# Attention-phase weight install moved from the Vector to the Scalar engine, top-k level loop unrolled by five, and last-expert scatter and accumulate reordered

A Trainium2 kernel in raw Bass, reviewed for correctness before it was run.

## The reference

~~~python
import numpy as np
import jax
import jax.numpy as jnp
def _softmax(x, axis=-1):
    return jax.nn.softmax(x, axis=axis)
def _gelu(x):
    return jax.nn.gelu(x, approximate=True)
def _silu(x):
    return jax.nn.silu(x)
def _sigmoid(x):
    return jax.nn.sigmoid(x)
def _layernorm(x, axis=-1, eps=1e-05):
    m = jnp.mean(x, axis=axis, keepdims=True)
    v = jnp.var(x, axis=axis, keepdims=True)
    return (x - m) / jnp.sqrt(v + eps)
def _scatter_add(tgt, idx, src, axis=0):
    return tgt.at[idx].add(src)
def _segment_sum(src, seg, n):
    return jax.ops.segment_sum(src, seg, n)
kernel_name = 'mk_seq_postln_d1_jaxref_r8_26aad3'
def setup_inputs(seed: int=0):
    np.random.seed(seed)
    _w = jnp.asarray
    def _L0_attn_setup():
        import jax, jax.numpy as jnp
        import numpy as np
        import math
        NUM_HEADS = 8
        D_HEAD = 128
        DEPTH = 1
        LAMBDA_INIT = 0.8 - 0.6 * math.exp(-0.3 * DEPTH)
        EPS = 1e-05
        key = jax.random.key(seed)
        ks = jax.random.split(key, 10)
        B, N, D = (2, 256, 128)
        s = 0.02
        return {'X': jax.random.normal(ks[0], (B, N, D), jnp.float32), 'Wq': jax.random.normal(ks[1], (2 * D_HEAD * NUM_HEADS, D), jnp.float32) * s, 'Wk': jax.random.normal(ks[2], (2 * D_HEAD * NUM_HEADS, D), jnp.float32) * s, 'Wv': jax.random.normal(ks[3], (2 * D_HEAD * NUM_HEADS, D), jnp.float32) * s, 'Wo': jax.random.normal(ks[4], (D, 2 * D_HEAD * NUM_HEADS), jnp.float32) * s, 'lambda_q1': jax.random.normal(ks[5], (NUM_HEADS, D_HEAD), jnp.float32) * 0.1, 'lambda_k1': jax.random.normal(ks[6], (NUM_HEADS, D_HEAD), jnp.float32) * 0.1, 'lambda_q2': jax.random.normal(ks[7], (NUM_HEADS, D_HEAD), jnp.float32) * 0.1, 'lambda_k2': jax.random.normal(ks[8], (NUM_HEADS, D_HEAD), jnp.float32) * 0.1, 'rms_scale': jnp.ones((2 * D_HEAD,), jnp.float32)}
    _L0_attn_in = _L0_attn_setup()
    def _L0_ffn_setup():
        import jax, jax.numpy as jnp
        import numpy as np
        NUM_EXPERTS = 8
        EXPERT_CAPACITY = 2.0
        key = jax.random.key(seed)
        k1, k2, k3, k4 = jax.random.split(key, 4)
        B, T, C, H, E = (4, 512, 128, 512, NUM_EXPERTS)
        x = jax.random.normal(k1, (B, T, C), jnp.float32)
        gate_w = jax.random.normal(k2, (C, E), jnp.float32) * 0.02
        w1 = jax.random.normal(k3, (E, C, H), jnp.float32) * 0.02
        w2 = jax.random.normal(k4, (E, H, C), jnp.float32) * 0.02
        return {'x': x, 'gate_w': gate_w, 'w1': w1, 'w2': w2}
    _L0_ffn_in = _L0_ffn_setup()
    _d = {'L0_attn_X': _L0_attn_in['X'], 'L0_attn_Wq': _L0_attn_in['Wq'], 'L0_attn_Wk': _L0_attn_in['Wk'], 'L0_attn_Wv': _L0_attn_in['Wv'], 'L0_attn_Wo': _L0_attn_in['Wo'], 'L0_attn_lambda_q1': _L0_attn_in['lambda_q1'], 'L0_attn_lambda_k1': _L0_attn_in['lambda_k1'], 'L0_attn_lambda_q2': _L0_attn_in['lambda_q2'], 'L0_attn_lambda_k2': _L0_attn_in['lambda_k2'], 'L0_attn_rms_scale': _L0_attn_in['rms_scale'], 'L0_ffn_gate_w': _L0_ffn_in['gate_w'], 'L0_ffn_w1': _L0_ffn_in['w1'], 'L0_ffn_w2': _L0_ffn_in['w2']}
    _x0 = _d['L0_attn_X']
    _d['L0_attn_X'] = jax.random.normal(jax.random.fold_in(jax.random.key(seed), 1), (2, 1024, 128), dtype=_x0.dtype)
    del _x0
    return _d
def reference(L0_attn_X, L0_attn_Wq, L0_attn_Wk, L0_attn_Wv, L0_attn_Wo, L0_attn_lambda_q1, L0_attn_lambda_k1, L0_attn_lambda_q2, L0_attn_lambda_k2, L0_attn_rms_scale, L0_ffn_gate_w, L0_ffn_w1, L0_ffn_w2):
    def _L0_attn_ref(X, Wq, Wk, Wv, Wo, lambda_q1, lambda_k1, lambda_q2, lambda_k2, rms_scale):
        import jax, jax.numpy as jnp
        import numpy as np
        import math
        NUM_HEADS = 8
        D_HEAD = 128
        DEPTH = 1
        LAMBDA_INIT = 0.8 - 0.6 * math.exp(-0.3 * DEPTH)
        EPS = 1e-05
        B, N, D = X.shape
        H, dh = (NUM_HEADS, D_HEAD)
        def proj(W):
            y = jnp.einsum('bnd,ed->bne', X, W)
            return y.reshape(B, N, H, 2 * dh).transpose(0, 2, 1, 3)
        Q = proj(Wq)
        K = proj(Wk)
        V = proj(Wv)
        Q1, Q2 = (Q[..., :dh], Q[..., dh:])
        K1, K2 = (K[..., :dh], K[..., dh:])
        lam1 = jnp.exp(jnp.sum(lambda_q1 * lambda_k1, axis=-1))
        lam2 = jnp.exp(jnp.sum(lambda_q2 * lambda_k2, axis=-1))
        lam = (lam1 - lam2 + LAMBDA_INIT)[None, :, None, None]
        scaling = 1.0 / math.sqrt(dh)
        A1 = jnp.einsum('bhqd,bhkd->bhqk', Q1, K1) * scaling
        A2 = jnp.einsum('bhqd,bhkd->bhqk', Q2, K2) * scaling
        attn = jax.nn.softmax(A1, axis=-1) - lam * jax.nn.softmax(A2, axis=-1)
        O = jnp.einsum('bhqk,bhkd->bhqd', attn, V)
        rms = jnp.sqrt(jnp.mean(O * O, axis=-1, keepdims=True) + EPS)
        O = O / rms * rms_scale
        O = O * (1.0 - LAMBDA_INIT)
        O = O.transpose(0, 2, 1, 3).reshape(B, N, H * 2 * dh)
        return jnp.einsum('bne,de->bnd', O, Wo)
    def _L0_ffn_ref(x, gate_w, w1, w2):
        import jax, jax.numpy as jnp
        import numpy as np
        NUM_EXPERTS = 8
        EXPERT_CAPACITY = 2.0
        B, T, C = x.shape
        E = gate_w.shape[1]
        cap = int(EXPERT_CAPACITY * T / E)
        scores = jnp.einsum('BTC,CE->BTE', x, gate_w)
        probs = jax.nn.softmax(scores, axis=-1)
        probs_et = jnp.transpose(probs, (0, 2, 1))
        top_p, top_idx = jax.lax.top_k(probs_et, cap)
        xin = jnp.take_along_axis(x[:, None, :, :], top_idx[..., None], axis=2)
        h = jax.nn.gelu(jnp.einsum('BElC,ECH->BElH', xin, w1), approximate=False)
        y = jnp.einsum('BElH,EHC->BElC', h, w2)
        y = y * top_p[..., None]
        b_idx = jnp.arange(B)[:, None, None]
        out = jnp.zeros((B, T, C), x.dtype).at[b_idx, top_idx].add(y)
        return out
    x = L0_attn_X
    x = _layernorm(x + _L0_attn_ref(x, L0_attn_Wq, L0_attn_Wk, L0_attn_Wv, L0_attn_Wo, L0_attn_lambda_q1, L0_attn_lambda_k1, L0_attn_lambda_q2, L0_attn_lambda_k2, L0_attn_rms_scale), axis=-1)
    x = _layernorm(x + _L0_ffn_ref(x, L0_ffn_gate_w, L0_ffn_w1, L0_ffn_w2), axis=-1)
    return x
_drawn_inputs = setup_inputs
def setup_inputs(seed=0):
    import zlib
    import numpy as np
    out = dict(_drawn_inputs(seed))
    spreads = {'L0_attn_rms_scale': (1.0, 0.2)}
    factors = {'L0_attn_lambda_k2': 3.025, 'L0_ffn_gate_w': 5.373, 'L0_ffn_w1': 4.805, 'L0_ffn_w2': 4.739}
    for name, (base, spread) in spreads.items():
        noise = np.random.default_rng([zlib.crc32(name.encode()), seed]).standard_normal(out[name].shape)
        drawn = base * np.exp(spread * noise) if base else spread * noise
        out[name] = jnp.asarray(drawn.astype(out[name].dtype))
    for name, factor in factors.items():
        out[name] = (out[name] * factor).astype(out[name].dtype)
    return out
~~~

## The kernel before

This version passed the check below.

Parts that the change does not touch are left out, as marked.

~~~python
import concourse.bass as bass
from concourse import mybir
from contextlib import ExitStack
import math
F32 = mybir.dt.float32
F32R = mybir.dt.float32r
I32 = mybir.dt.int32
ALU = mybir.AluOpType
ACT = mybir.ActivationFunctionType
AX = mybir.AxisListType
def need(eng, sem, value):
    if isinstance(value, int) and value <= 0:
        return
    eng.wait_ge(sem, value)
def build(nc, X, Wq, Wk, Wv, Wo, lq1, lk1, lq2, lk2, rms_scale, gate_w, w1, w2, out):
    B, N, D = X.shape
    H, DH = lq1.shape
    DV = 2 * DH
    E = gate_w.shape[1]
    F = w1.shape[2]
    P = 128
    QT = N // P
    KT = N // P
    TPH = B * QT
    GT = 4
    GPH = TPH // GT
    NC = 512
    NCH = N // NC
    PER = KT // GT
    CAP = int(2.0 * N / E)
    LAMBDA_INIT = 0.8 - 0.6 * math.exp(-0.3)
    SCALE = 1.0 / math.sqrt(DH)
    EPS = 1e-5
    WWN = DV + D
    FT = F // P
    FD = FT // 2
    CT = CAP // P
    SL = B * CAP
    assert CAP % P == 0 and SL == NC
    R = B * E
    REP = P // R
    LB = REP.bit_length() - 1
    LEVELS = 30 // LB
    LAG_T = 1
    LAG_U = 6
    LAG_O = 10
    LAG_Y = 11
    AT_QB, AT_WT, AT_WP, AT_M, AT_QA = (1, 2), 4, 6, 9, (11, 13)
    AT_LN = (18, 19, 20, 21, 22)
    AT_WW = 10
    ctx = ExitStack()
    with ctx:
        def sb(name, shape, dt=F32):
            return ctx.enter_context(nc.sbuf_tensor(name, shape, dt))
        def ps(name, shape, dt=F32):
            return ctx.enter_context(nc.psum_tensor(name, shape, dt))
        def sem(name):
            return ctx.enter_context(nc.semaphore(name))
# ... lines 59 to 114 left out
        gat = at_hi[:, 0].rearrange("p k n -> p (k n)").rearrange("p (b t s) -> p b t s", b=B, s=CAP)
        sca = at_lo[:, 0].rearrange("p k n -> p (k n)").rearrange("p (b s t) -> p b s t", b=B, t=N)
        xs_hi, xs_lo = u_hi, u_lo
        gelu = attn[:, :, :].rearrange("p a (c n) -> p (a c) n", n=SL)
        g_hi = q_hi[:, 0].rearrange("p m (c n) -> p (m c) n", n=SL)
        g_lo = q_lo[:, 0].rearrange("p m (c n) -> p (m c) n", n=SL)
        yt = osq[:, :, :].rearrange("p a n -> p (a n)")
        y_hi = q_hi[:, 1, 0, 0:SL].rearrange("p (s d) -> p s d", d=D)
        y_lo = q_lo[:, 1, 0, 0:SL].rearrange("p (s d) -> p s d", d=D)
        prod = at32[:, 1, :].rearrange("p (a n) -> p a n", n=NC)
        weights = sb("weights", [P, B * N])
        slot_of = prob[:, 1].rearrange("p m n -> p (m n)")
        slot_row = sb("slot_row", [P, CAP])
        slot_col = sb("slot_col", [P, CT])
        slot_row_i = sb("slot_row_i", [P, CAP], I32)
        slot_col_i = sb("slot_col_i", [P, CT], I32)
        slot_tok = sb("slot_tok", [P, QT, R])
        slot_e = sb("slot_e", [P, QT, B])
        tick = sb("tick", [P, B])
# ... lines 134 to 152 left out
        w_dram = nc.dram_tensor("w_dram", (R, N), F32).ap()
        slot_dram = nc.dram_tensor("slot_dram", (R, N), F32).ap()
# ... lines 155 to 208 left out
        def o_bank(r, last):
            if not last or r < TPH - LAG_O:
                return o_ps[:, :]
            return ring[r % 4 // 2][:, (r % 2) * NC:(r % 2 + 1) * NC]
        def exists(h, r, first):
            return not (first and r < 0)
        block = ctx.enter_context(nc.Block())
        def heads(eng, slot):
            for i in range(TPH):
                slot(0, i, True, False, False)
            with eng.Fori(1, H - 1) as h:
                for i in range(TPH):
                    slot(h, i, False, False, False)
            for i in range(TPH):
                slot(H - 1, i, False, True, False)
            for i in range(TPH, TPH + LAG_Y):
                slot(H - 1, i, False, True, True)
        def experts(eng, step_of):
            step_of(0, True, False)
            step_of(1, False, False)
            with eng.Fori(2, E - 2) as e:
                step_of(e, False, False)
            step_of(E - 2, False, False)
            step_of(E - 1, False, False)
            step_of(E, False, True)
        def is_at(e, n):
            return isinstance(e, int) and e == n
        @block.sync
        def _(sp):
            for b in range(B):
                sp.dma_start(xres[:, b * QT:(b + 1) * QT, :],
                             X[b].rearrange("(t p) d -> p t d", p=P)).then_inc(x_in[b], 16)
            wq_v = Wq.rearrange("(h m e) d -> h e m d", m=2, e=P)
            wk_v = Wk.rearrange("(h m e) d -> h e m d", m=2, e=P)
            wv_v = Wv.rearrange("(h m e) d -> h e m d", m=2, e=P)
# ... lines 244 to 296 left out
            def next_weights(e):
                for b in range(B):
                    sp.wait_ge(prod_ready, NCH * (B * (e - 1) + b + 1))
                    load_row(weights, w_dram, e, b, w_in)
            for e in (1, 2):
# ... lines 302 to 318 left out
        def _(pool):
# ... lines 320 to 334 left out
            for b in range(B):
                pool.wait_ge(xk_hi_done, b + 1)
                s = slice(b * QT, (b + 1) * QT)
                pool.tensor_tensor(xk_lo[:, s, :], xres[:, s, :], xk_hi[:, s, :].bitcast(F32),
                                   ALU.subtract).then_inc(xk_split, 1)
            def slot(h, i, first, last, tail):
                t = TPH * h + i
                r = i - LAG_T
# ... lines 343 to 372 left out
                if exists(h, r, first) and r < (TPH - 1 if last else TPH):
                    tt = t - LAG_T
                    pool.wait_ge(at_hi_done, tt + 1)
                    pool.tensor_tensor(at_lo[:, g, :, c], src, at_hi[:, g, :, c].bitcast(F32),
                                       ALU.subtract).then_inc(at_split, 1)
                if tail and i == AT_LN[3]:
                    ln_factors(0)
            heads(pool, slot)
            pool.memset(grp[:, :], 1.0).then_inc(topk_const, 1)
            pool.memset(base[:, :], 0).then_inc(topk_const, 1)
            pool.memset(pw[:, :], float(2 ** (LB * (LEVELS - 1)))).then_inc(topk_const, 1)
            pool.iota(jcur[:, :], pattern=[[0, 1]], base=0, channel_multiplier=1).then_inc(topk_const, 1)
            by_group = grp[:, :].rearrange("p (g j) -> p g j", j=REP)
# ... lines 386 to 395 left out
            for b in range(B):
                s = slice(b * QT, (b + 1) * QT)
                pool.wait_ge(x1_hi_done, b + 1)
                pool.tensor_tensor(x1_lo[:, s, :], x1[:, s, :], x1_hi[:, s, :].bitcast(F32),
                                   ALU.subtract).then_inc(x1_split, 1)
            def w_lower(raw, hi, lo, hi_done, split, e):
                pool.wait_ge(hi_done, e + 1)
                pool.tensor_tensor(lo, raw.rearrange("p (f c) -> p f c", c=P), hi.bitcast(F32),
                                  ALU.subtract).then_inc(split, 1)
            w_lower(w1_raw, w1_hi, w1_lo, w1_hi_done, w1_split, 0)
            w_lower(w2_raw, w2_hi, w2_lo, w2_hi_done, w2_split, 0)
            def add_out(e):
                for k in range(B * NCH):
                    n = B * NCH * e + k
                    pool.wait_ge(prod_ready, n + 1)
                    c = slice(k * NC, (k + 1) * NC)
                    pool.tensor_tensor(acc_t[:, c], acc_t[:, c], prod[:, k % 2, :], ALU.add).then_inc(acc_added, 1)
            def ffn(e, first, tail):
                if not tail:
                    for f in range(FD, FT):
                        pool.wait_ge(g_hi_done, FT * e + f + 1)
                        pool.tensor_tensor(g_lo[:, f, :], gelu[:, f, :], g_hi[:, f, :].bitcast(F32),
                                           ALU.subtract).then_inc(g_split_p, 1)
                    if not is_at(e, E - 1):
                        w_lower(w1_raw, w1_hi, w1_lo, w1_hi_done, w1_split, e + 1)
                if not first:
                    add_out(e - 1)
                if not tail and not is_at(e, E - 1):
                    w_lower(w2_raw, w2_hi, w2_lo, w2_hi_done, w2_split, e + 1)
            experts(pool, ffn)
            for n in range(B, 2 * B):
                ln_factors(n)
        @block.scalar
        def _(act):
            for b in range(B):
                act.wait_ge(xt_ready, b + 1)
                act.activation(xt_hi[:, b * N:(b + 1) * N], ring[b][:, :], ACT.Copy).then_inc(xt_hi_done, 1)
            def q_round(h, which, maps=(0, 1)):
                for m in maps:
                    b = 1 if which == "b" else 0
                    for c in range(NCH):
                        cols = slice(c * NC, (c + 1) * NC)
                        act.wait_ge(q_ready, NCH * q_index(h, which, m) + c + 1)
                        act.activation(q_hi[:, b, m, cols], ring[m][:, cols], ACT.Copy).then_inc(q_hi_done, 1)
            def ln_squares(n):
                b = n % B
# ... lines 442 to 447 left out
            def slot(h, i, first, last, tail):
# ... lines 449 to 451 left out
                        q_round(h, "b", (m,))
                    if not last and i == AT_QA[m]:
                        q_round(h + 1, "a", (m,))
                r = i - LAG_O
                if r % GT == 0 and exists(h, r, first) and r < TPH:
                    g = GPH * h + r // GT
                    need(act, u_ready, g + 1)
                    need(act, o_ready, GT * g)
                    act.activation(u_hi[:, :], u_ps[:, :], ACT.Copy).then_inc(u_hi_done, 1)
                if not tail:
                    par = i % 2
                    for m in range(2):
                        need(act, negmax_ready, 2 * t + m + 1)
                        need(act, attn_ready, t - 1)
                        if m == 0:
                            need(act, s1sq_ready, t - TPH + 1)
                        sums = psum1[:, i:i + 1] if m == 0 else psum2[:, par:par + 1]
                        act.activation(prob[:, par, m, :], ring[m][:, :], ACT.Exp, bias=negmax[:, par, m:m + 1],
                                       accum_out=sums).then_inc(prob_ready, 1)
                q_rounds(0)
                r = i - LAG_T
                if exists(h, r, first) and r < TPH:
                    tt = t - LAG_T
                    act.wait_ge(t_ready, tt + 1)
                    need(act, at_split, tt - 1)
                    act.activation(at32[:, r % 2, :], t_ps[:, :], ACT.Copy).then_inc(t_copied, 1)
                q_rounds(1)
                r = i - LAG_O
                if exists(h, r, first) and r < TPH:
                    tt, par = t - LAG_O, r % 2
                    act.wait_ge(o_ready, tt + 1)
                    need(act, var_ready, tt - 1)
                    need(act, ssq_ready, tt - 1)
# ... lines 485 to 489 left out
            for b in range(B):
                if b > 0:
                    ln_squares(b)
                act.wait_ge(x1t_ready, b + 1)
                act.activation(acc_t[:, b * N:(b + 1) * N], x1t_ps[b][:, :], ACT.Copy).then_inc(x1t_copied, 1)
            for b in range(B):
                s = slice(b * QT, (b + 1) * QT)
                act.activation(x1_hi[:, s, :], x1[:, s, :], ACT.Copy).then_inc(x1_hi_done, 1)
            act.wait_ge(gate_step, 2)
            act.activation(pr[:, :, :], pr[:, :, :], ACT.Exp).then_inc(gate_exp, 1)
            act.activation(gelu_first[:, :], eps_c[:, :], ACT.Gelu).then_inc(ticked, 1)
            def w_round(raw, hi, came, used, hi_done, e):
                act.wait_ge(came, 16 * (e + 1))
                if not is_at(e, 0):
                    act.wait_ge(*used)
                act.activation(hi, raw.rearrange("p (f c) -> p f c", c=P), ACT.Copy).then_inc(hi_done, 1)
            def xs_copy(e):
                for part, (dst, src) in enumerate(((xs_hi, u_ps), (xs_lo, o_ps))):
                    act.wait_ge(xs_ready, 2 * (e + 1))
                    if part == 0 and not is_at(e, 0):
                        act.wait_ge(up_ready, FT * e)
                    act.activation(dst[:, :], src[:, :], ACT.Copy).then_inc(xs_copied, 1)
            w_round(w1_raw, w1_hi, w1_in, None, w1_hi_done, 0)
            w_round(w2_raw, w2_hi, w2_in, None, w2_hi_done, 0)
            xs_copy(0)
            def ffn(e, first, tail):
                if tail:
                    return
                for f in range(FT + 1):
                    if f < FT:
# ... lines 520 to 522 left out
                        else:
                            need(act, g_split_p, (FT - FD) * (e - 1) + f - FD + 1)
                        act.activation(gelu[:, f, :], ring[0][:, (f % 2) * SL:(f % 2 + 1) * SL],
                                       ACT.Gelu).then_inc(gelu_ready, 1)
                    if f > 0:
                        act.wait_ge(gelu_ready, FT * e + f)
                        need(act, down_ready, e)
                        act.activation(g_hi[:, f - 1, :], gelu[:, f - 1, :], ACT.Copy).then_inc(g_hi_done, 1)
                if not is_at(e, E - 1):
                    w_round(w1_raw, w1_hi, w1_in, (up_ready, FT * (e + 1)), w1_hi_done, e + 1)
                    xs_copy(e + 1)
                act.wait_ge(down_ready, e + 1)
                need(act, y_ready, e)
                act.activation(yt, t_ps[:, 0:SL], ACT.Copy).then_inc(yt_copied, 1)
                if not is_at(e, E - 1):
                    w_round(w2_raw, w2_hi, w2_in, (down_ready, e + 1), w2_hi_done, e + 1)
                act.wait_ge(y_ready, e + 1)
                need(act, out_ready, B * NCH * e)
                act.activation(y_hi, t_ps[:, NC:NC + SL].rearrange("p (s d) -> p s d", d=D),
                               ACT.Copy).then_inc(y_hi_done, 1)
            experts(act, ffn)
            for n in range(B, 2 * B):
                ln_squares(n)
        @block.vector
        def _(dve):
            for b in range(B):
                dve.wait_ge(x_in[b], 16)
                s = slice(b * QT, (b + 1) * QT)
                dve.tensor_copy(xk_hi[:, s, :], xres[:, s, :]).then_inc(xk_hi_done, 1)
            for b in range(B):
                c = slice(b * N, (b + 1) * N)
                dve.wait_ge(xt_hi_done, b + 1)
                dve.tensor_tensor(xt_lo[:, c], ring[b][:, :], xt_hi[:, c].bitcast(F32),
                                  ALU.subtract).then_inc(xt_split, 1)
            def m_parts(h):
                dve.wait_ge(m_ready, h + 1)
# ... lines 559 to 561 left out
                dve.scalar_tensor_tensor(out=m_lo[:, :, :], in0=src, scalar=SCALE, in1=m_hi[:, :, :].bitcast(F32),
                                         op0=ALU.mult, op1=ALU.subtract).then_inc(m_split, 1)
            def q_parts(h, which, maps=(0, 1)):
                for m in maps:
                    b = 1 if which == "b" else 0
                    for c in range(NCH):
                        cols = slice(c * NC, (c + 1) * NC)
                        dve.wait_ge(q_hi_done, NCH * q_index(h, which, m) + c + 1)
                        dve.tensor_tensor(q_lo[:, b, m, cols], ring[m][:, cols], q_hi[:, b, m, cols].bitcast(F32),
                                          ALU.subtract).then_inc(q_split, 1)
            def layer_norm(n):
                b = n % B
# ... lines 574 to 581 left out
                dve.wait_ge(ln_mean, n + 1)
                dve.tensor_tensor(rows_n, src, wide(stat[:, 3, s]), ALU.subtract).then_inc(ln_cent, 1)
            def layer_norm_sums(n):
                s = slice((n % B) * QT, (n % B + 1) * QT)
# ... lines 586 to 602 left out
            dve.wait_ge(lam_exp, 1)
            dve.tensor_tensor(lam_s[:, 0:1], lam_s[:, 3:4], lam_s[:, 2:3], ALU.subtract).then_inc(lam_sum, 1)
            dve.wait_ge(lam_sum, 3)
            dve.tensor_scalar(lam_s[:, 1:2], lam_s[:, 0:1], -LAMBDA_INIT, None, ALU.add).then_inc(lam_sum, 1)
# ... lines 607 to 609 left out
            def slot(h, i, first, last, tail):
                t = TPH * h + i
                par = i % 2
                def head_lambda():
                    need(dve, coef_ready, t)
                    dve.tensor_copy(neglam_h[:, :], neglam[:, bass.ds(h, 1)]).then_inc(lam_head, 1)
                if i == 0 and not first:
                    head_lambda()
                def row_max(m):
                    dve.wait_ge(scores_ready, 2 * t + m + 1)
                    need(dve, prob_ready, 2 * (t - 2) + m + 1)
                    dve.tensor_reduce(negmax[:, par, m:m + 1], ring[m][:, :], axis=AX.X, op=ALU.max,
                                      negate=True).then_inc(negmax_ready, 1)
                if not tail and i == AT_WW:
                    dve.wait_ge(wp_split, h + 1)
                    need(dve, o_ready, t - AT_WW)
                    dve.tensor_copy(ww_hi[:, :], wwn_hi[:, :].bitcast(F32)).then_inc(ww_installed, 1)
                    dve.tensor_copy(ww_lo[:, :], wwn_lo[:, :].bitcast(F32)).then_inc(ww_installed, 1)
                if not tail:
                    row_max(0)
                r = i - LAG_O
                if r % GT == 0 and exists(h, r, first) and r < TPH:
                    g = GPH * h + r // GT
                    dve.wait_ge(u_hi_done, g + 1)
                    dve.tensor_tensor(u_lo[:, :], u_ps[:, :], u_hi[:, :].bitcast(F32),
                                      ALU.subtract).then_inc(u_split, 1)
                if not tail:
                    row_max(1)
                if first and i == 0:
                    dve.wait_ge(lam_ps, 1)
                    dve.tensor_copy(neglam[:, :], o_ps[:, 0:H]).then_inc(lam_ready, 1)
# ... lines 641 to 661 left out
                if not tail and i == AT_WP:
                    dve.wait_ge(wp_ready, h + 1)
                    dve.tensor_copy(wwn_hi[:, DV:WWN], ring[0][:, 0:D]).then_inc(wp_hi_done, 1)
                    dve.wait_ge(wp_hi_done, h + 1)
                    dve.tensor_tensor(wwn_lo[:, DV:WWN], ring[0][:, 0:D], wwn_hi[:, DV:WWN].bitcast(F32),
                                      ALU.subtract).then_inc(wp_split, 1)
                if not tail and i == AT_WT:
                    dve.wait_ge(wt_ready, h + 1)
                    need(dve, ww_installed, 2 * h)
                    dve.tensor_copy(wwn_hi[:, 0:DV], ring[1][:, 0:DV]).then_inc(wt_hi_done, 1)
                    dve.wait_ge(wt_hi_done, h + 1)
                    dve.tensor_tensor(wwn_lo[:, 0:DV], ring[1][:, 0:DV], wwn_hi[:, 0:DV].bitcast(F32),
                                      ALU.subtract).then_inc(wt_split, 1)
                    for m in range(2):
                        dve.tensor_scalar(wot_s[:, m, :], ring[1][:, NC + m * D:NC + (m + 1) * D],
                                          rms_c[:, m:m + 1], None, ALU.mult).then_inc(wt_split, 1)
                if not tail:
                    dve.wait_ge(prob_ready, 2 * t + 2)
# ... lines 680 to 691 left out
                if tail and i == TPH - 1 + LAG_T:
# ... lines 693 to 700 left out
                    dve.tensor_tensor(at_lo[:, g, :, c], src, at_hi[:, g, :, c].bitcast(F32),
                                      ALU.subtract).then_inc(at_split, 1)
                if tail and i == AT_LN[0]:
                    dve.wait_ge(y_added, TPH * (H - 1) + QT)
# ... lines 705 to 725 left out
            dve.wait_ge(gate_step, 1)
            dve.tensor_tensor(pv, lg, over_e(pst[:, 0, :]), ALU.subtract).then_inc(gate_step, 1)
            dve.wait_ge(gate_exp, 1)
            dve.reduce_sum(pst[:, 1, :], pv, AX.X).then_inc(gate_step, 1)
            dve.wait_ge(gate_step, 3)
            dve.reciprocal(pst[:, 2, :], pst[:, 1, :]).then_inc(gate_step, 1)
            dve.wait_ge(gate_step, 4)
            dve.tensor_tensor(pr_rep.rearrange("p (t e j) -> p t e j", e=E, j=REP),
                              pv.unsqueeze(3).broadcast_to([P, TPH, E, REP]),
                              pst[:, 2, :].unsqueeze(2).unsqueeze(3).broadcast_to([P, TPH, E, REP]),
                              ALU.mult).then_inc(gate_step, 1)
            dve.wait_ge(rows_ready, 1)
            dve.tensor_copy(rows, t_ps[:, :]).then_inc(rows_copied, 1)
            dve.wait_ge(rows_copied, 1)
            with dve.Fori(0, LEVELS) as lv:
                dve.wait_ge(next_ready, 1 + 3 * lv)
                dve.tensor_tensor(cand[:, :], base[:, :], jcur[:, :], ALU.bitwise_or).then_inc(cand_ready, 1)
                dve.wait_ge(cand_ready, lv + 1)
                dve.tensor_scalar(tie, rows, cand[:, :].bitcast(F32), None, ALU.is_ge, ALU.add,
                                  accum_out=cnt[:, :]).then_inc(cnt_ready, 1)
                dve.tensor_scalar(jcur[:, :], jcur[:, :], LB, None,
                                  ALU.logical_shift_right).then_inc(next_ready, 1)
                dve.wait_ge(cnt_ready, lv + 1)
                dve.tensor_scalar(hit[:, :], cnt[:, :], CAP - 0.5, None, ALU.is_ge).then_inc(hit_ready, 1)
                dve.wait_ge(votes_ready, lv + 1)
                dve.tensor_scalar(step[:, :], u_ps[:, 0:1], -1.0, pw[:, :], ALU.add,
                                  ALU.mult).then_inc(step_ready, 1)
                dve.wait_ge(step_ready, lv + 1)
                dve.tensor_tensor(base[:, :], base[:, :], step[:, :], ALU.bitwise_or).then_inc(next_ready, 1)
                dve.tensor_scalar(pw[:, :], pw[:, :], 1.0 / REP, None, ALU.mult).then_inc(next_ready, 1)
            dve.wait_ge(next_ready, 1 + 3 * LEVELS)
            thr = base[:, :].bitcast(F32)
            dve.tensor_scalar(tie, rows, thr, None, ALU.is_gt, ALU.add, accum_out=cnt_gt[:, :]).then_inc(tie_step, 1)
            dve.wait_ge(tie_step, 1)
            dve.tensor_scalar(free_n[:, :], cnt_gt[:, :], -1.0, float(CAP), ALU.mult, ALU.add).then_inc(tie_step, 1)
            dve.tensor_scalar(tie, rows, thr, None, ALU.is_equal).then_inc(tie_step, 1)
            dve.wait_ge(tie_step, 3)
            dve.tensor_tensor_scan(cum, tie, tie, 0.0, ALU.add, ALU.max).then_inc(tie_step, 1)
            dve.wait_ge(tie_step, 4)
            dve.scalar_tensor_tensor(out=tie, in0=cum, scalar=free_n[:, :], in1=tie, op0=ALU.is_gt,
                                     op1=ALU.mult).then_inc(tie_step, 1)
            dve.wait_ge(tie_step, 5)
            dve.scalar_tensor_tensor(out=tie, in0=rows, scalar=thr, in1=tie, op0=ALU.is_ge,
                                     op1=ALU.subtract).then_inc(tie_step, 1)
            dve.wait_ge(tie_step, 6)
            dve.tensor_tensor_scan(cum, tie, tie, 0.0, ALU.add, ALU.max).then_inc(tie_step, 1)
            dve.wait_ge(tie_step, 7)
            dve.tensor_tensor(cum, cum, tie, ALU.mult).then_inc(tie_step, 1)
            def gather_ones(e):
                for b in range(B):
# ... lines 776 to 784 left out
                    last_c.then_inc(gat_ready, 1)
            def scatter_ones(e):
                for b in range(B):
                    dve.wait_ge(slots_in[b], 16 * (e + 1))
                    need(dve, out_ready, B * NCH * (e - 1) + NCH * (b + 1))
                    dve.tensor_copy(tick[:, b:b + 1], slot_col[:, 0:1]).then_inc(ticked, 1)
                    for j in range(CT):
                        last_c = dve.tensor_scalar(sca[:, b, j, :], slot_of[:, b * N:(b + 1) * N],
                                                   slot_col[:, j:j + 1], None, ALU.is_equal)
                    last_c.then_inc(sca_ready, 1)
            def weighted(e):
                for k in range(B * NCH):
                    n, b = B * NCH * e + k, k // NCH
                    if k % NCH == 0:
                        dve.wait_ge(w_in[b], 16 * (e + 1))
                    dve.wait_ge(out_ready, n + 1)
                    need(dve, acc_added, n - 1)
                    dve.tensor_tensor(prod[:, k % 2, :], ring[1][:, (k % 2) * NC:(k % 2 + 1) * NC],
                                      weights[:, k * NC:(k + 1) * NC], ALU.mult).then_inc(prod_ready, 1)
            dve.wait_ge(slot_tok_ready, 1)
            dve.tensor_copy(slot_tok[:, :, :], t_ps[:, :].rearrange("p (t r j) -> p t r j", r=R, j=REP)[:, :, :, 0]
                            ).then_inc(slot_tok_copied, 1)
            dve.wait_ge(slot_tok_copied, 3)
            gather_ones(0)
            gather_ones(1)
            def ffn(e, first, tail):
                if not tail:
                    for f in range(FD):
                        dve.wait_ge(g_hi_done, FT * e + f + 1)
                        dve.tensor_tensor(g_lo[:, f, :], gelu[:, f, :], g_hi[:, f, :].bitcast(F32),
                                          ALU.subtract).then_inc(g_split, 1)
                    if not is_at(e, E - 2) and not is_at(e, E - 1):
                        gather_ones(e + 2)
                if not first:
                    weighted(e - 1)
                if not tail:
                    dve.wait_ge(y_hi_done, e + 1)
                    dve.tensor_tensor(y_lo, t_ps[:, NC:NC + SL].rearrange("p (s d) -> p s d", d=D),
                                      y_hi.bitcast(F32), ALU.subtract).then_inc(y_split, 1)
                    scatter_ones(e)
            experts(dve, ffn)
            for n in range(B, 2 * B):
                dve.wait_ge(back_ready, n - B + 1)
                layer_norm(n)
            for n in range(B, 2 * B):
                layer_norm_sums(n)
            for n in range(B, 2 * B):
                layer_norm_end(n)
        @block.tensor
        def _(pe):
            pe.wait_ge(const_ready, 5)
            for b in range(B):
# ... lines 837 to 839 left out
                last_t.then_inc(xt_ready, 1)
            def three(dst, a_hi, a_lo, b_hi, b_lo, start=True, stop=True):
                pe.matmul(dst, a_hi, b_hi, start=start, stop=False)
                pe.matmul(dst, a_hi, b_lo, start=False, stop=False)
# ... lines 844 to 861 left out
            q_product(0, "a")
            def slot(h, i, first, last, tail):
                t = TPH * h + i
                if not tail:
                    b, qt = i // QT, i % QT
                    q = slice(qt * P, (qt + 1) * P)
                    for m in range(2):
# ... lines 869 to 871 left out
                        if i == AT_WT + 1 and m == 1:
                            pe.wait_ge(wt_split, 3 * (h + 1))
                        if i == AT_WP + 1 and m == 0:
                            pe.wait_ge(wp_split, h + 1)
                        if i == 0:
                            pe.wait_ge(q_split, NCH * (q_index(h, "a", m) + 1))
                        if i == QT:
                            pe.wait_ge(q_split, NCH * (q_index(h, "b", m) + 1))
                        for c in range(NCH):
                            if i == AT_QB[m] + 1:
                                pe.wait_ge(q_split, NCH * q_index(h, "b", m) + c + 1)
                            if i == AT_QA[m] + 1 and not last:
                                pe.wait_ge(q_split, NCH * q_index(h + 1, "a", m) + c + 1)
                            cols = slice(b * N + c * NC, b * N + (c + 1) * NC)
                            last_s = three(ring[m][:, c * NC:(c + 1) * NC], q_hi[:, b, m, q], q_lo[:, b, m, q],
                                           xt_hi[:, cols], xt_lo[:, cols])
                        last_s.then_inc(scores_ready, 1)
                if first and i == 0:
                    pe.wait_ge(lam_diag, 1)
                    pe.matmul(o_ps[:, 0:H], ones[0:H, :], lam_d[:, :], start=True, stop=True).then_inc(lam_ps, 1)
                r = i - LAG_T
                if exists(h, r, first) and r < TPH:
# ... lines 894 to 937 left out
                if exists(h, r, first) and r < TPH:
# ... lines 939 to 942 left out
                    if r == 0:
                        pe.wait_ge(ww_installed, 2 * (h + 1))
                    if not tail:
                        need(pe, y_added, tt)
# ... lines 947 to 950 left out
                    q = slice(j * P, (j + 1) * P)
                    three(o_bank(r, last)[:, 0:WWN], u_hi[:, q], u_lo[:, q], ww_hi[:, :], ww_lo[:, :]).then_inc(o_ready, 1)
                put_in = [i == AT_QB[1] and not tail, i == AT_QA[1] and not last, i == AT_WT and not tail]
                if any(put_in):
# ... lines 955 to 969 left out
            for b in range(B):
# ... lines 971 to 975 left out
                for j in range(QT):
                    last_g = pe.matmul(o_ps[:, j * R + b * E:j * R + (b + 1) * E],
                                       acc_t[:, b * N + j * P:b * N + (j + 1) * P], gate_s[:, :],
                                       start=True, stop=True)
            last_g.then_inc(gate_ready, 1)
            pe.wait_ge(gate_step, 5)
            for j in range(QT):
                last_r = pe.transpose(t_ps[:, j * P:(j + 1) * P], pr_rep[:, j * P:(j + 1) * P], ident[:, :])
            last_r.then_inc(rows_ready, 1)
            pe.wait_ge(topk_const, 6)
            with pe.Fori(0, LEVELS) as lv:
                pe.wait_ge(hit_ready, lv + 1)
                pe.matmul(u_ps[:, 0:1], grp[:, :], hit[:, :], start=True, stop=True).then_inc(votes_ready, 1)
            pe.wait_ge(tie_step, 8)
            for j in range(QT):
                last_t = pe.transpose(t_ps[:, j * P:(j + 1) * P], cum[:, j * P:(j + 1) * P], ident[:, :])
            last_t.then_inc(slot_tok_ready, 1)
            def gather(e):
                for b in range(B):
                    pe.wait_ge(gat_ready, 2 * e + b + 1)
                    for part, (dst, src) in enumerate(((u_ps, x1_hi), (o_ps, x1_lo))):
                        if b == 0 and part == 0 and not is_at(e, 0):
                            pe.wait_ge(xs_copied, 2 * e)
                        for j in range(QT):
# ... lines 1000 to 1009 left out
            def down(e):
                pe.wait_ge(w2_split, e + 1)
                need(pe, yt_copied, e)
                for f in range(FT):
                    if f < FD:
                        pe.wait_ge(g_split, FD * e + f + 1)
                    else:
                        pe.wait_ge(g_split_p, (FT - FD) * e + f - FD + 1)
                    last_d = three(t_ps[:, 0:SL], w2_hi[:, f, :], w2_lo[:, f, :], g_hi[:, f, :], g_lo[:, f, :],
                                   start=(f == 0), stop=(f == FT - 1))
                last_d.then_inc(down_ready, 1)
            def y_slots(e):
                pe.wait_ge(yt_copied, e + 1)
                need(pe, y_split, e)
                for j in range(B * CT):
                    last_t = pe.transpose(t_ps[:, NC + j * P:NC + (j + 1) * P], yt[:, j * P:(j + 1) * P],
                                          ident[:, :])
                last_t.then_inc(y_ready, 1)
            def scatter(e):
                pe.wait_ge(y_split, e + 1)
                for k in range(B * NCH):
                    n, b, c = B * NCH * e + k, k // NCH, k % NCH
                    if c == 0:
                        pe.wait_ge(sca_ready, 2 * e + b + 1)
                    need(pe, prod_ready, n - 1)
                    for j in range(CT):
                        for part, y_part in enumerate((y_hi, y_lo)):
                            last_o = pe.matmul(ring[1][:, (k % 2) * NC:(k % 2 + 1) * NC], y_part[:, b * CT + j, :],
                                               sca[:, b, j, c * NC:(c + 1) * NC],
                                               start=(j == 0 and part == 0), stop=(j == CT - 1 and part == 1))
                    last_o.then_inc(out_ready, 1)
            pe.wait_ge(x1_split, B)
            gather(0)
            def ffn(e, first, tail):
                if not tail:
                    up(e)
                    if not is_at(e, E - 1):
                        gather(e + 1)
                    down(e)
                if not first:
                    scatter(e - 1)
                if not tail:
                    y_slots(e)
            experts(pe, ffn)
            for b in range(B):
                pe.wait_ge(acc_added, B * NCH * (E - 1) + NCH * (b + 1))
                for j in range(QT):
                    last_t = pe.transpose(ring[b][:, j * P:(j + 1) * P],
                                          acc_t[:, b * N + j * P:b * N + (j + 1) * P], ident[:, :])
                last_t.then_inc(back_ready, 1)
_INS = ["L0_attn_X", "L0_attn_Wq", "L0_attn_Wk", "L0_attn_Wv", "L0_attn_Wo", "L0_attn_lambda_q1",
        "L0_attn_lambda_k1", "L0_attn_lambda_q2", "L0_attn_lambda_k2", "L0_attn_rms_scale",
        "L0_ffn_gate_w", "L0_ffn_w1", "L0_ffn_w2"]
def kernel(**inputs):
# ... lines 1064 to 1068 left out
    for name in _INS:
        a = np.ascontiguousarray(inputs[name])
        arrays[f"in_{name}"] = a
        args.append(nc.dram_tensor(f"in_{name}", a.shape, mybir.dt.from_np(a.dtype), kind="ExternalInput").ap())
    shape = inputs["L0_attn_X"].shape
    out = nc.dram_tensor("out_x", shape, F32, kind="ExternalOutput").ap()
# ... lines 1075 to 1078 left out
~~~

## The change

The change shortens the critical paths of the fused differential-attention and expert-choice kernel. The per-head copy of `wwn_hi`/`wwn_lo` into `ww_hi`/`ww_lo` moves from the Vector engine to the Scalar engine, and the ten-level threshold search runs as two loop turns of five unrolled levels. For the last expert, the transposed result gets its own `y_hi_last`/`y_lo_last` buffers, so its split can overlap the previous expert's scatter. GpSimd lowers the next `w2` between the two halves of the output accumulation.

~~~diff
--- before.py
+++ after.py
@@ -40,8 +40,10 @@
     R = B * E
     REP = P // R
     LB = REP.bit_length() - 1
     LEVELS = 30 // LB
+    LEVELS_PT = 5
+    assert LEVELS * LB == 30 and LEVELS % LEVELS_PT == 0
     LAG_T = 1
     LAG_U = 6
     LAG_O = 10
     LAG_Y = 11
@@ -120,8 +122,10 @@
         g_lo = q_lo[:, 0].rearrange("p m (c n) -> p (m c) n", n=SL)
         yt = osq[:, :, :].rearrange("p a n -> p (a n)")
         y_hi = q_hi[:, 1, 0, 0:SL].rearrange("p (s d) -> p s d", d=D)
         y_lo = q_lo[:, 1, 0, 0:SL].rearrange("p (s d) -> p s d", d=D)
+        y_hi_last = q_hi[:, 1, 1, 0:SL].rearrange("p (s d) -> p s d", d=D)
+        y_lo_last = q_lo[:, 1, 1, 0:SL].rearrange("p (s d) -> p s d", d=D)
         prod = at32[:, 1, :].rearrange("p (a n) -> p a n", n=NC)
         weights = sb("weights", [P, B * N])
         slot_of = prob[:, 1].rearrange("p m n -> p (m n)")
         slot_row = sb("slot_row", [P, CAP])
@@ -230,8 +234,10 @@
                 step_of(e, False, False)
             step_of(E - 2, False, False)
             step_of(E - 1, False, False)
             step_of(E, False, True)
+        def y_parts(e):
+            return (y_hi_last, y_lo_last) if is_at(e, E - 1) else (y_hi, y_lo)
         def is_at(e, n):
             return isinstance(e, int) and e == n
         @block.sync
         def _(sp):
@@ -403,10 +409,10 @@
                 pool.tensor_tensor(lo, raw.rearrange("p (f c) -> p f c", c=P), hi.bitcast(F32),
                                   ALU.subtract).then_inc(split, 1)
             w_lower(w1_raw, w1_hi, w1_lo, w1_hi_done, w1_split, 0)
             w_lower(w2_raw, w2_hi, w2_lo, w2_hi_done, w2_split, 0)
-            def add_out(e):
-                for k in range(B * NCH):
+            def add_out(e, ks):
+                for k in ks:
                     n = B * NCH * e + k
                     pool.wait_ge(prod_ready, n + 1)
                     c = slice(k * NC, (k + 1) * NC)
                     pool.tensor_tensor(acc_t[:, c], acc_t[:, c], prod[:, k % 2, :], ALU.add).then_inc(acc_added, 1)
@@ -418,11 +424,13 @@
                                            ALU.subtract).then_inc(g_split_p, 1)
                     if not is_at(e, E - 1):
                         w_lower(w1_raw, w1_hi, w1_lo, w1_hi_done, w1_split, e + 1)
                 if not first:
-                    add_out(e - 1)
+                    add_out(e - 1, range(NCH))
                 if not tail and not is_at(e, E - 1):
                     w_lower(w2_raw, w2_hi, w2_lo, w2_hi_done, w2_split, e + 1)
+                if not first:
+                    add_out(e - 1, range(NCH, B * NCH))
             experts(pool, ffn)
             for n in range(B, 2 * B):
                 ln_factors(n)
         @block.scalar
@@ -457,8 +465,14 @@
                     g = GPH * h + r // GT
                     need(act, u_ready, g + 1)
                     need(act, o_ready, GT * g)
                     act.activation(u_hi[:, :], u_ps[:, :], ACT.Copy).then_inc(u_hi_done, 1)
+                if not tail and i == AT_WW:
+                    act.wait_ge(wp_split, h + 1)
+                    act.wait_ge(wt_split, 3 * (h + 1))
+                    need(act, o_ready, t - AT_WW)
+                    act.activation(ww_hi[:, :], wwn_hi[:, :].bitcast(F32), ACT.Copy).then_inc(ww_installed, 1)
+                    act.activation(ww_lo[:, :], wwn_lo[:, :].bitcast(F32), ACT.Copy).then_inc(ww_installed, 1)
                 if not tail:
                     par = i % 2
                     for m in range(2):
                         need(act, negmax_ready, 2 * t + m + 1)
@@ -536,10 +550,11 @@
                 act.activation(yt, t_ps[:, 0:SL], ACT.Copy).then_inc(yt_copied, 1)
                 if not is_at(e, E - 1):
                     w_round(w2_raw, w2_hi, w2_in, (down_ready, e + 1), w2_hi_done, e + 1)
                 act.wait_ge(y_ready, e + 1)
-                need(act, out_ready, B * NCH * e)
-                act.activation(y_hi, t_ps[:, NC:NC + SL].rearrange("p (s d) -> p s d", d=D),
+                if not is_at(e, E - 1):
+                    need(act, out_ready, B * NCH * e)
+                act.activation(y_parts(e)[0], t_ps[:, NC:NC + SL].rearrange("p (s d) -> p s d", d=D),
                                ACT.Copy).then_inc(y_hi_done, 1)
             experts(act, ffn)
             for n in range(B, 2 * B):
                 ln_squares(n)
@@ -619,15 +634,8 @@
                     dve.wait_ge(scores_ready, 2 * t + m + 1)
                     need(dve, prob_ready, 2 * (t - 2) + m + 1)
                     dve.tensor_reduce(negmax[:, par, m:m + 1], ring[m][:, :], axis=AX.X, op=ALU.max,
                                       negate=True).then_inc(negmax_ready, 1)
-                if not tail and i == AT_WW:
-                    dve.wait_ge(wp_split, h + 1)
-                    need(dve, o_ready, t - AT_WW)
-                    dve.tensor_copy(ww_hi[:, :], wwn_hi[:, :].bitcast(F32)).then_inc(ww_installed, 1)
-                    dve.tensor_copy(ww_lo[:, :], wwn_lo[:, :].bitcast(F32)).then_inc(ww_installed, 1)
-                if not tail:
-                    row_max(0)
                 r = i - LAG_O
                 if r % GT == 0 and exists(h, r, first) and r < TPH:
                     g = GPH * h + r // GT
                     dve.wait_ge(u_hi_done, g + 1)
@@ -736,9 +744,9 @@
                               ALU.mult).then_inc(gate_step, 1)
             dve.wait_ge(rows_ready, 1)
             dve.tensor_copy(rows, t_ps[:, :]).then_inc(rows_copied, 1)
             dve.wait_ge(rows_copied, 1)
-            with dve.Fori(0, LEVELS) as lv:
+            def level(lv):
                 dve.wait_ge(next_ready, 1 + 3 * lv)
                 dve.tensor_tensor(cand[:, :], base[:, :], jcur[:, :], ALU.bitwise_or).then_inc(cand_ready, 1)
                 dve.wait_ge(cand_ready, lv + 1)
                 dve.tensor_scalar(tie, rows, cand[:, :].bitcast(F32), None, ALU.is_ge, ALU.add,
@@ -752,8 +760,11 @@
                                   ALU.mult).then_inc(step_ready, 1)
                 dve.wait_ge(step_ready, lv + 1)
                 dve.tensor_tensor(base[:, :], base[:, :], step[:, :], ALU.bitwise_or).then_inc(next_ready, 1)
                 dve.tensor_scalar(pw[:, :], pw[:, :], 1.0 / REP, None, ALU.mult).then_inc(next_ready, 1)
+            with dve.Fori(0, LEVELS // LEVELS_PT) as turn:
+                for k in range(LEVELS_PT):
+                    level(LEVELS_PT * turn + k)
             dve.wait_ge(next_ready, 1 + 3 * LEVELS)
             thr = base[:, :].bitcast(F32)
             dve.tensor_scalar(tie, rows, thr, None, ALU.is_gt, ALU.add, accum_out=cnt_gt[:, :]).then_inc(tie_step, 1)
             dve.wait_ge(tie_step, 1)
@@ -791,10 +802,14 @@
                     for j in range(CT):
                         last_c = dve.tensor_scalar(sca[:, b, j, :], slot_of[:, b * N:(b + 1) * N],
                                                    slot_col[:, j:j + 1], None, ALU.is_equal)
                     last_c.then_inc(sca_ready, 1)
-            def weighted(e):
-                for k in range(B * NCH):
+            def y_lower(e):
+                dve.wait_ge(y_hi_done, e + 1)
+                dve.tensor_tensor(y_parts(e)[1], t_ps[:, NC:NC + SL].rearrange("p (s d) -> p s d", d=D),
+                                  y_parts(e)[0].bitcast(F32), ALU.subtract).then_inc(y_split, 1)
+            def weighted(e, ks=range(B * NCH)):
+                for k in ks:
                     n, b = B * NCH * e + k, k // NCH
                     if k % NCH == 0:
                         dve.wait_ge(w_in[b], 16 * (e + 1))
                     dve.wait_ge(out_ready, n + 1)
@@ -814,14 +829,18 @@
                         dve.tensor_tensor(g_lo[:, f, :], gelu[:, f, :], g_hi[:, f, :].bitcast(F32),
                                           ALU.subtract).then_inc(g_split, 1)
                     if not is_at(e, E - 2) and not is_at(e, E - 1):
                         gather_ones(e + 2)
+                if is_at(e, E - 1):
+                    weighted(e - 1, range(NCH))
+                    y_lower(e)
+                    weighted(e - 1, range(NCH, B * NCH))
+                    scatter_ones(e)
+                    return
                 if not first:
                     weighted(e - 1)
                 if not tail:
-                    dve.wait_ge(y_hi_done, e + 1)
-                    dve.tensor_tensor(y_lo, t_ps[:, NC:NC + SL].rearrange("p (s d) -> p s d", d=D),
-                                      y_hi.bitcast(F32), ALU.subtract).then_inc(y_split, 1)
+                    y_lower(e)
                     scatter_ones(e)
             experts(dve, ffn)
             for n in range(B, 2 * B):
                 dve.wait_ge(back_ready, n - B + 1)
@@ -982,11 +1001,12 @@
             for j in range(QT):
                 last_r = pe.transpose(t_ps[:, j * P:(j + 1) * P], pr_rep[:, j * P:(j + 1) * P], ident[:, :])
             last_r.then_inc(rows_ready, 1)
             pe.wait_ge(topk_const, 6)
-            with pe.Fori(0, LEVELS) as lv:
-                pe.wait_ge(hit_ready, lv + 1)
-                pe.matmul(u_ps[:, 0:1], grp[:, :], hit[:, :], start=True, stop=True).then_inc(votes_ready, 1)
+            with pe.Fori(0, LEVELS // LEVELS_PT) as turn:
+                for k in range(LEVELS_PT):
+                    pe.wait_ge(hit_ready, LEVELS_PT * turn + k + 1)
+                    pe.matmul(u_ps[:, 0:1], grp[:, :], hit[:, :], start=True, stop=True).then_inc(votes_ready, 1)
             pe.wait_ge(tie_step, 8)
             for j in range(QT):
                 last_t = pe.transpose(t_ps[:, j * P:(j + 1) * P], cum[:, j * P:(j + 1) * P], ident[:, :])
             last_t.then_inc(slot_tok_ready, 1)
@@ -1024,17 +1044,17 @@
                 for j in range(B * CT):
                     last_t = pe.transpose(t_ps[:, NC + j * P:NC + (j + 1) * P], yt[:, j * P:(j + 1) * P],
                                           ident[:, :])
                 last_t.then_inc(y_ready, 1)
-            def scatter(e):
+            def scatter(e, ks=range(B * NCH)):
                 pe.wait_ge(y_split, e + 1)
-                for k in range(B * NCH):
+                for k in ks:
                     n, b, c = B * NCH * e + k, k // NCH, k % NCH
                     if c == 0:
                         pe.wait_ge(sca_ready, 2 * e + b + 1)
                     need(pe, prod_ready, n - 1)
                     for j in range(CT):
-                        for part, y_part in enumerate((y_hi, y_lo)):
+                        for part, y_part in enumerate(y_parts(e)):
                             last_o = pe.matmul(ring[1][:, (k % 2) * NC:(k % 2 + 1) * NC], y_part[:, b * CT + j, :],
                                                sca[:, b, j, c * NC:(c + 1) * NC],
                                                start=(j == 0 and part == 0), stop=(j == CT - 1 and part == 1))
                     last_o.then_inc(out_ready, 1)
@@ -1045,8 +1065,13 @@
                     up(e)
                     if not is_at(e, E - 1):
                         gather(e + 1)
                     down(e)
+                if is_at(e, E - 1):
+                    scatter(e - 1, range(NCH))
+                    y_slots(e)
+                    scatter(e - 1, range(NCH, B * NCH))
+                    return
                 if not first:
                     scatter(e - 1)
                 if not tail:
                     y_slots(e)
~~~

## The check

The check is the build for the chip, then a run in the instruction-level simulator with its race detector on. The run must end, and the outputs must be finite and agree with the reference within bounds. The ways it can end:

A. it passes
B. a data race: two accesses to the same memory (SBUF, PSUM or DRAM) that nothing orders, a PSUM bank conflict among them
C. a semaphore race: a wait that different increments can meet, or an increment or clear that is not ordered with a wait and can change what the wait sees
D. deadlock or hang: instructions wait on each other for ever, whether the build finds the cycle, the simulator stops, or the run times out
E. NaN or inf turns up in an output or on the way
F. wrong values: finite, but they differ from the reference by more than the check allows
G. a read of memory that was never written or still holds another tile's data, or an access out of bounds
H. the build refuses the kernel: no space, an operand or instruction that the hardware rules do not allow, or a check of the builder such as low-precision accumulation
I. the chip stops the program with an error

## The review, before the run

**Least trusted place: the Vector `slot` after the install moved out.** The hunk removes the `AT_WW` block and also these two lines:

`if not tail:`
`    row_max(0)`

No added line puts the call back. `row_max(1)` survives further down as unchanged context. The left-out lines are the same in both versions, and the old visible code already made the two increments per tile that the counts expect.

Count for h = 0, i = 0, t = 0:
- PE writes both score maps, so `scores_ready` = 2.
- DVE skips map 0. `row_max(1)` waits for `scores_ready` 2, writes `negmax[:, 0, 1:2]` and raises `negmax_ready` to 1.
- ACT, m = 0, runs `need(act, negmax_ready, 2 * t + m + 1)`, which is 1. The wrong increment meets it. The Exp takes `bias=negmax[:, 0, 0:1]`, which no visible instruction writes now. `prob_ready` becomes 1.
- ACT, m = 1, waits for `negmax_ready` >= 2.
- DVE, still in slot 0, reaches `dve.wait_ge(prob_ready, 2 * t + 2)`, which is 2. Only ACT's m = 1 Exp can supply that increment.
- DVE's next `negmax_ready` increment belongs to slot 1, behind that wait.

ACT waits for DVE and DVE waits for ACT, and no other engine increments either semaphore. The kernel stops in its first attention slot.

One NaN event precedes the stop. The m = 0 bias is probably NaN, because never-written SBUF is NaN-filled. A simulator that rejects non-finite intermediates would report that first. The stated check tests that the run ends and that the outputs are finite, so the stall is the likelier report.

**The rest of the change, checked as if slot 0 could finish:**
- `ww_hi`/`ww_lo` on ACT: the new waits `wp_split` h+1 and `wt_split` 3(h+1) cover both column ranges of `wwn`. `need(act, o_ready, t - AT_WW)` is 16h, so the previous head's products have finished reading. PE still waits `ww_installed` 2(h+1), and the next `wwn` write waits 2h. Safe.
- Top-k: R = 16, REP = 8, LB = 3, LEVELS = 10. Two turns of five give lv = 0..9 on both DVE and PE. The `hit_ready`, `votes_ready` and `next_ready` counts are unchanged. Safe.
- PE, last expert: `scatter(6, 0..1)`, `y_slots(7)`, `scatter(6, 2..3)`. At k = 2, n = 26 needs `prod_ready` 25; at k = 3 it needs 26. DVE makes both before `y_lower(7)`. No cycle.
- `y_hi_last` sits in `q_hi[:, 1, 1]`, apart from `y_hi` in `q_hi[:, 1, 0]` and `g_hi` in `q_hi[:, 0]`. Dropping ACT's `out_ready` wait for e = 7 is therefore sound. The tail scatter picks the same pair through `y_parts(7)`.
- `t_ps[:, NC:]`: `y_slots(7)` waits `y_split` 7, so the earlier reader is done.
- GpSimd `add_out` split: the lowering of `w2` waits for `w2_hi_done`, which follows `down(e)`. `weighted` at k = 3 needs only two adds of that expert, both issued before the lowering. No cycle in the visible code.
- `scatter_ones(7)` still waits for expert 6's `out_ready`, so `sca` is not overwritten early.
- Builder rules: the new ACT copies have the form of the existing `u_hi` copy, and the `Fori` expressions stay affine. Nothing suggests a refusal.

No unordered pair appears before the stall. ACT's read of `ring[0]` is ordered through `row_max(1)`, which waited for both score maps.

Chances: A 2%, B 2%, C 2%, D 60%, E 17%, F 2%, G 13%, H 1%, I 1%.

Forecast: D

## The result

The version read memory that it had not written, or went out of bounds.

~~~text
RuntimeError: Attempt to read data for sbuf tensor negmax (id: 42) accessed memory that's uninitialized
~~~

## The repair

A later version passed the same check. Against the failing version:

~~~diff
--- before.py
+++ after.py
@@ -629,18 +629,20 @@
                     need(dve, coef_ready, t)
                     dve.tensor_copy(neglam_h[:, :], neglam[:, bass.ds(h, 1)]).then_inc(lam_head, 1)
                 if i == 0 and not first:
                     head_lambda()
                 def row_max(m):
                     dve.wait_ge(scores_ready, 2 * t + m + 1)
                     need(dve, prob_ready, 2 * (t - 2) + m + 1)
                     dve.tensor_reduce(negmax[:, par, m:m + 1], ring[m][:, :], axis=AX.X, op=ALU.max,
                                       negate=True).then_inc(negmax_ready, 1)
+                if not tail:
+                    row_max(0)
                 r = i - LAG_O
                 if r % GT == 0 and exists(h, r, first) and r < TPH:
                     g = GPH * h + r // GT
                     dve.wait_ge(u_hi_done, g + 1)
                     dve.tensor_tensor(u_lo[:, :], u_ps[:, :], u_hi[:, :].bitcast(F32),
                                       ALU.subtract).then_inc(u_split, 1)
                 if not tail:
                     row_max(1)
                 if first and i == 0:
~~~

## Why

**The fault.** The Vector hunk of the change takes seven lines out of `slot`. Five of them are the `AT_WW` install, which reappears on the Scalar engine. The other two are

`if not tail:`
`    row_max(0)`

and no added line puts them back. `row_max` remains defined, and `row_max(1)` still runs. So the only visible instruction that writes `negmax[:, par, 0:1]` is gone.

**The order of events, slot h = 0, i = 0.** Here t = 0 and par = 0, and TPH = 2 · 8 = 16.

- The tensor engine fills both score maps, so `scores_ready` reaches 2.
- The Vector engine skips map 0. `row_max(1)` waits for `scores_ready` 2; its wait on `prob_ready` is for 2 · (0 − 2) + 2 = −2, so `need` emits nothing. It writes `negmax[:, 0, 1:2]` and raises `negmax_ready` to 1.
- The Scalar engine, m = 0, runs `need(act, negmax_ready, 2 * t + m + 1)`, which is 1. The increment that belongs to map 1 meets it. The next two waits are for −1 and −15, so they emit nothing.
- The Exp then takes `bias=negmax[:, par, m:m + 1]`, that is `negmax[:, 0, 0:1]`. Nothing visible has written that column, and the simulator refuses the read: "sbuf tensor negmax (id: 42) accessed memory that's uninitialized".

**The stall behind it.** In Scalar code order the m = 0 Exp comes first, then the m = 1 wait for `negmax_ready` 2. In Vector code order `row_max(1)` comes first, then `dve.wait_ge(prob_ready, 2 * t + 2)`, and only the next slot offers another `negmax_ready` increment. Had the read been let through, the Scalar engine would wait at m = 1 for the Vector engine. The Vector engine would wait for that same m = 1 Exp. The run ended at the read, so this stall is not run.

**The repair.** Its only two added lines restore `if not tail:` and `row_max(0)` at their old place, ahead of the `u_lo` split. Map 0's negated maximum is written again. `negmax_ready` rises by two per tile, so value 2t + 1 comes from map 0 and 2t + 2 from map 1. That cures the missing write and the count together. A `memset` of `negmax` alone would only have quieted the read and left the count one short per tile (not run).

Nothing else differs between the failing and the passing version. The install on the Scalar engine, the unrolled level loop, the `y_hi_last` buffers and the split `add_out` and `scatter` all stand in the version that passed. They did not cause the failure.

**Not settled.** The message names the tensor, not the instruction, the engine or the column. The Exp is the only reader of `negmax` in the printed code, and the two-line repair agrees with it.

## On a chip

Yes: by the code's counts, the first m = 0 Exp would take whatever bytes SBUF held as its bias, and then the Scalar engine would wait for `negmax_ready` 2 while the Vector engine waited for `prob_ready` 2, so the kernel would hang. This rests on the code, and on the Trainium skill's "Debugging Trainium Hangs", which names an unsatisfiable set of semaphore waits as a cause of hangs; it was not run on a chip.

## The review in hindsight

The review named the cause, the lost `row_max(0)`, counted the wrong increment through to the Exp, and then chose D where the result is G, to which it gave 13%.

The step that went wrong is "One NaN event precedes the stop. The m = 0 bias is probably NaN, because never-written SBUF is NaN-filled." It assumed that the read of a never-written column goes through and merely yields NaN. The next two sentences then weighed a NaN report against the stall and did not mention a refusal of the read itself.

The review's own list held the deciding order. It said of the m = 0 bias that "no visible instruction writes now" that column, and it put that Exp before the m = 1 wait that closes the stall. The code shows a read of unwritten memory just before the Scalar wait that closes the stall, which should have made G the first candidate. The code alone does not show that the simulator stops at that read; the run does.

## What to carry to other kernels

When a block moves to another engine, match every removed line to an added one; a neighbouring call can leave with the block, as `row_max(0)` did here. When a producer is lost, count its semaphore: if a sibling instruction raises the same one, the consumer's first wait can be met by the wrong increment and its read goes ahead. Then place the unwritten read and the wait that closes the stall in their engine's code order, because a simulator that refuses the read ends the run there if it comes first; here the run ended at the read.
